# A change to a kernel

A Trainium2 kernel in raw Bass. Each change is traced through the code before it is run; then its result is given, and at the end why.

## The inputs

From the reference program:

~~~python
kernel_name = 'mk_adaln_d1_jaxref_r8_ed7e6e'
~~~

The reference program's inputs, by name, type and shape:

~~~text
L0_attn_x: float32 [16, 512, 128]
L0_attn_norm_g: float32 [128]
L0_attn_norm_b: float32 [128]
L0_attn_f_Win: float32 [512, 128]
L0_attn_f_convw: float32 [256, 1, 4]
L0_attn_f_convb: float32 [256]
L0_attn_f_Wx: float32 [40, 256]
L0_attn_f_Wdt: float32 [256, 8]
L0_attn_f_bdt: float32 [256]
L0_attn_f_Alog: float32 [256, 16]
L0_attn_f_D: float32 [256]
L0_attn_f_Wout: float32 [128, 256]
L0_attn_b_Win: float32 [512, 128]
L0_attn_b_convw: float32 [256, 1, 4]
L0_attn_b_convb: float32 [256]
L0_attn_b_Wx: float32 [40, 256]
L0_attn_b_Wdt: float32 [256, 8]
L0_attn_b_bdt: float32 [256]
L0_attn_b_Alog: float32 [256, 16]
L0_attn_b_D: float32 [256]
L0_attn_b_Wout: float32 [128, 256]
L0_ffn_gate_w: float32 [128, 8]
L0_ffn_ew1: float32 [8, 128, 256]
L0_ffn_ew2: float32 [8, 128, 256]
L0_ffn_ew3: float32 [8, 256, 128]
L0_ffn_sw1: float32 [128, 256]
L0_ffn_sw2: float32 [128, 256]
L0_ffn_sw3: float32 [256, 128]
L0_c: float32 [16, 128]
L0_wmod: float32 [128, 768]
~~~

## The kernel

This version passes the check below. Parts that the changes do not touch are left out, as marked.

~~~python
import concourse.bass as bass
from concourse import mybir
from contextlib import ExitStack
NB, T, D = 16, 512, 128
P = 128
NT = T // P
E = 2 * D
NH = E // P
N = 16
R = 8
TAPS = 4
NX = 8
NE = NX + 1
HID = 2 * D
EPS = 1e-5
STEPS = 2 * N
PAD = TAPS - 1
KINDS = 6
XN = 0
U, DTR, BCP, DT, Z, VT = 0, 2, 3, 4, 6, 8
PREP = 10
POSTF = 1 + 2 * PREP
PIECES = POSTF + NH
POSTB, PROJ, H2T, GATE, DOWN = 0, 2, 3, 4, 5
PREP_SLOT = (20, 4)
U_AT, DTR_AT, DT_AT, Z_AT, V_AT, VT_AT = 0, 3, 4, 6, 7, 8
LN_SLOT, XN_SLOT, RES_SLOT = 14, 19, 19
POST_F_SLOT = 17
POSTB_SLOT, PROJ_SLOT, FX_SLOT, LN3_SLOT, H2T_SLOT, GATE_SLOT = 1, 4, 5, 6, 8, 9
UP_SLOT, DOWN_SLOT = 9, 13
def piece(d, kind, half=0):
    return 1 + PREP * d + kind + half
def up_at(slot):
    k = slot - UP_SLOT
    return k if 0 <= k < 2 * NE else None
def down_at(slot):
    e, odd = divmod(slot - DOWN_SLOT, 2)
    return e if 0 <= e < NE and not odd else None
ORDER = [NX] + list(range(NX))
def adaln_mamba_moe(nc, t, out):
    f32, u32 = mybir.dt.float32, mybir.dt.uint32
    ALU, ACT = mybir.AluOpType, mybir.ActivationFunctionType
    ctx = ExitStack()
    with ctx:
        def sb(name, shape, dt=f32):
            return ctx.enter_context(nc.sbuf_tensor(name, shape, dt))
        def ps(name, shape):
            return ctx.enter_context(nc.psum_tensor(name, shape, f32))
        def sem(name):
            return ctx.enter_context(nc.semaphore(name))
        ident = sb("ident", [P, P])
# ... lines 52 to 59 left out
        wcT = [sb(f"wcT{d}", [D, NH, TAPS, P]) for d in range(2)]
        wzT = [sb(f"wzT{d}", [D, NH, P]) for d in range(2)]
        wxT = [sb(f"wxT{d}", [P, NH, R + 2 * N]) for d in range(2)]
        wdtT = [sb(f"wdtT{d}", [R, NH, P]) for d in range(2)]
# ... lines 64 to 88 left out
        th = sb("th", [P, 2, T])
        u = [sb(f"u{d}", [P, NH, T]) for d in range(2)]
        zs = [sb(f"zs{d}", [P, NH, T]) for d in range(2)]
        dtr = sb("dtr", [R, T])
        bc = [sb(f"bc{d}", [P, NT, 2 * N]) for d in range(2)]
        xb = sb("xb", [P, NH, T])
        ab = sb("ab", [P, NH, T])
        dt_ = [sb(f"dt{d}", [P, NH, T]) for d in range(2)]
        v = xb
        vT = [sb(f"vT{d}", [P, NT, E]) for d in range(2)]
        bt = sb("bt", [P, 2, NT, E])
        a = [sb(f"a{d}", [P, 2, NH, T]) for d in range(2)]
        h = sb("h", [P, 2, NH, T])
        acc = [sb(f"acc{d}", [P, NT, E]) for d in range(2)]
        def part(buf, rows, lo, shape):
            flat = buf.rearrange("p a b c -> p (a b c)") if len(buf.shape) == 4 else buf.rearrange("p a b -> p (a b)")
            size = 1
            for k in shape:
                size *= k
            flat = flat[0:rows, lo:lo + size]
            if len(shape) == 1:
                return flat
            if len(shape) == 2:
                return flat.rearrange("p (a b) -> p a b", b=shape[1])
            return flat.rearrange("p (a b c) -> p a b c", b=shape[1], c=shape[2])
        win_tap = [part(bt[:, :, :, :], P, d * NH * TAPS * D, [NH, TAPS, D]) for d in range(2)]
# ... lines 115 to 144 left out
        act = sb("act", [P, 2, 2, T])
        facc = sb("facc", [P, NT, D])
        osb = sb("osb", [P, NT, D])
        psB = ps("psB", [P, NH * T])
        psH = ps("psH", [P, NT * E])
        psP = ps("psP", [P, T])
        F0 = ps("F0", [P, T])
        F1 = ps("F1", [P, T])
        F2 = ps("F2", [P, T])
        mod_dram = nc.dram_tensor("mod_table", (NB, KINDS * D), f32, kind="Internal").ap()
        loaded = sem("loaded")
        const_ok = sem("const_ok")
        ident_ok = sem("ident_ok")
        taps_ok = sem("taps_ok")
        wt_tr = sem("wt_tr")
        wt_ev = sem("wt_ev")
# ... lines 161 to 173 left out
        pP_full = sem("pP_full")
        pP_free = sem("pP_free")
        th_s = sem("th_s")
        silu_s = sem("silu_s")
        sp_s = sem("sp_s")
        dt_s = sem("dt_s")
        v_s = sem("v_s")
        bt_s = sem("bt_s")
        pB_full = sem("pB_full")
        a_s = sem("a_s")
        h_s = sem("h_s")
        pH_full = sem("pH_full")
# ... lines 186 to 207 left out
        GATES = 13
        GATE_D = 6
        LOADS = 16 * 29
        MOD_STEPS = 12
        CONSTS = 8
        block = ctx.enter_context(nc.Block())
        def wait(eng, s, value):
            if not (isinstance(value, int) and value <= 0):
                eng.wait_ge(s, value)
        def passes(eng, body):
            body(0, True, False, False)
            body(1, True, True, False)
            with eng.Fori(2, NB - 1) as b:
                body(b, True, True, False)
            body(NB - 1, True, True, True)
            body(NB, False, True, True)
        @block.sync
        def _(sp):
# ... lines 226 to 257 left out
            def load(b):
                wait(sp, rN_s, 2 * b)
                sp.dma_start(x[:, :, :], t["x"][bass.ds(b, 1)].rearrange("a (k p) d -> p (a k) d", p=P))\
                    .then_inc(x_in, 16)
                row = mod_dram[bass.ds(b, 1), 0:3 * D].broadcast_to([P, 3 * D])
                sp.dma_start(modA[:, :, :].rearrange("p k d -> p (k d)"), row).then_inc(modA_in, 16)
            load(0)
            def body(b, scan, ffn, last):
                if ffn:
                    fb = b - 1
                    wait(sp, o_s, 2 * fb)
                    row = mod_dram[bass.ds(fb, 1), 2 * D:6 * D].broadcast_to([P, 4 * D])
                    sp.dma_start(modF[:, :, :].rearrange("p k d -> p (k d)"), row).then_inc(modF_in, 16)
                if scan and not last:
                    load(b + 1)
                if ffn:
                    sp.wait_ge(o_s, 2 * fb + 2)
                    sp.dma_start(out[bass.ds(fb, 1)].rearrange("a (k p) d -> p (a k) d", p=P), osb[:, :, :])\
                        .then_inc(out_d, 16)
            passes(sp, body)
            sp.wait_ge(out_d, 16 * NB)
        @block.gpsimd
        def _(pool):
# ... lines 281 to 285 left out
            g.iota(iota8[:, :], pattern=[[1, NX]], base=0, channel_multiplier=0,
                   allow_small_or_imprecise_dtypes=True).then_inc(const_ok, 1)
            g.memset(mhalf[:, :], -0.5).then_inc(const_ok, 1)
            def over_tiles(row):
                return row.unsqueeze(1).broadcast_to([P, NT, D])
            def bmul(step, d, n):
                wait(pool, pB_full, step - 1)
                if n == 0:
                    wait(pool, pP_free, PIECES * bmul.b + piece(d, VT, 1) + 1)
                g.tensor_tensor(bt[:, n % 2, :, :], vT[d][:, :, :],
                                bc[d][:, :, n:n + 1].broadcast_to([P, NT, E]), ALU.mult).then_inc(bt_s, 1)
            def rsqrt(dst, src):
                return g.tensor_tensor(dst, src, mhalf[:, :], ALU.pow)
            def norms(b, slot):
                if slot == LN_SLOT:
                    if isinstance(b, int) and b == 0:
                        pool.wait_ge(const_ok, CONSTS)
                    pool.wait_ge(lnA, 20 * b + 10)
                    rsqrt(rstd[:, :], stat[:, :, 3]).then_inc(rstdA, 1)
                if slot == LN_SLOT + 2:
                    pool.wait_ge(zA, 8 * b + 4)
                    pool.wait_ge(modA_in, 16 * b + 16)
                    wait(pool, pP_full, PIECES * (b - 1) + XN + 1)
                    g.tensor_tensor(xn[:, :, :], z1[:, :, :], over_tiles(modA[:, 1, :]), ALU.mult).then_inc(h1_s, 1)
                    pool.wait_ge(h1_s, 2 * b + 1)
                    g.tensor_tensor(z1[:, :, :], xn[:, :, :], over_tiles(modA[:, 0, :]), ALU.add).then_inc(h1_s, 1)
                if slot == LN_SLOT + 3:
                    pool.wait_ge(lnA, 20 * b + 20)
                    rsqrt(rstd[:, :], stat[:, :, 3]).then_inc(rstdA, 1)
                if slot == RES_SLOT:
                    wait(pool, rC_s, b)
                    g.tensor_tensor(rN[:, :, :], z1[:, :, :], over_tiles(modA[:, 2, :]), ALU.mult).then_inc(rN_s, 1)
                    pool.wait_ge(rN_s, 2 * b + 1)
                    pool.wait_ge(x_in, 16 * b + 16)
                    g.tensor_tensor(rN[:, :, :], rN[:, :, :], x[:, :, :], ALU.add).then_inc(rN_s, 1)
            def make_v(b, d):
                pool.wait_ge(dt_s, 2 * b + d + 1)
                wait(pool, pP_full, PIECES * (b - 1) + piece(1, VT, 1) + 1 if d == 0
                     else PIECES * b + piece(0, VT, 1) + 1)
                g.tensor_tensor(v[:, :, :], u[d][:, :, :], dt_[d][:, :, :], ALU.mult).then_inc(v_s, 1)
            def gate_y(b, d, half):
                if d == 0:
                    pool.wait_ge(pP_free, PIECES * b + POSTF + half + 1)
                    wait(pool, F2_full, (DOWN + NE) * (b - 1) + PROJ + 1)
                else:
                    pool.wait_ge(F2_free, (DOWN + 1) * b + POSTB + half + 1)
                g.tensor_tensor(yg[d][:, half, :], yt[d][:, :], zs[d][:, half, :], ALU.mult).then_inc(yg_s[d], 1)
            def ffn_side(fb, slot):
                if slot - POSTB_SLOT in (1, 2):
                    gate_y(fb, 1, slot - POSTB_SLOT - 1)
                if slot == FX_SLOT:
                    pool.wait_ge(F2_free, (DOWN + 1) * fb + PROJ + 1)
                    pool.wait_ge(rC_s, fb + 1)
                    wait(pool, o_s, 2 * fb)
                    g.tensor_tensor(x2[:, :, :], fx[:, :, :], rC[:, :, :], ALU.add).then_inc(x2_s, 1)
                if slot == LN3_SLOT:
                    pool.wait_ge(lnF, 10 * fb + 10)
                    rsqrt(rstdF[:, :], statF[:, :, 3]).then_inc(rstdF_s, 1)
                if slot == LN3_SLOT + 1:
                    pool.wait_ge(zF_s, NT * fb + NT)
                    g.tensor_tensor(fx[:, :, :], zF[:, :, :], over_tiles(modF[:, 2, :]), ALU.mult).then_inc(h2_s, 1)
                    pool.wait_ge(h2_s, 2 * fb + 1)
                    g.tensor_tensor(zF[:, :, :], fx[:, :, :], over_tiles(modF[:, 1, :]), ALU.add).then_inc(h2_s, 1)
                k = up_at(slot - 2)
                if k is not None:
                    at = 2 * NE * fb + k
                    pool.wait_ge(pf_s, at + 1)
                    pool.wait_ge(F1_free, at + 1)
                    wait(pool, F2_full, (DOWN + NE) * fb + DOWN + k // 2 - 1 if k >= 4 else (DOWN + NE) * fb)
                    g.tensor_tensor(act[:, k // 2 % 2, k % 2, :], pf[:, k % 2, :], gf[:, k % 3, :], ALU.mult)\
                        .then_inc(act_s, 1)
                if slot == STEPS - 1:
                    pool.wait_ge(facc_s, NX * NT * fb + NX * NT)
                    g.tensor_tensor(fx[:, :, :], facc[:, :, :], over_tiles(modF[:, 3, :]), ALU.mult).then_inc(o_s, 1)
                    pool.wait_ge(o_s, 2 * fb + 1)
                    wait(pool, out_d, 16 * fb)
                    g.tensor_tensor(osb[:, :, :], fx[:, :, :], x2[:, :, :], ALU.add).then_inc(o_s, 1)
            def side(b, slot, prep_b, prep_f, post_f):
                if post_f and slot - POST_F_SLOT in (1, 2):
                    gate_y(b, 0, slot - POST_F_SLOT - 1)
                if prep_f is not None:
                    norms(prep_f, slot)
                    if slot == PREP_SLOT[0] + V_AT:
                        make_v(prep_f, 0)
                if prep_b and slot == PREP_SLOT[1] + V_AT:
                    make_v(b, 1)
            for slot in range(STEPS):
                side(-1, slot, False, 0, False)
            bmul.b = 0
            bmul(0, 0, 0)
            def body(b, scan, ffn, last):
                for slot in range(STEPS):
                    if scan:
                        nxt = slot + 1
                        if nxt < STEPS:
                            bmul.b = b
                            bmul(STEPS * b + nxt, nxt // N, nxt % N)
                        elif not last:
                            bmul.b = b + 1
                            bmul(STEPS * b + nxt, 0, 0)
                    if scan:
                        side(b, slot, True, None if last else b + 1, True)
                    if ffn:
                        ffn_side(b - 1, slot)
            passes(pool, body)
        @block.scalar
        def _(act_e):
# ... lines 393 to 398 left out
            for d in range(2):
                s.activation(aneg[d][:, :, :], aneg[d][:, :, :], ACT.Copy, scale=-1.0).then_inc(halved, 1)
                s.activation(convb[d][:, :], convb[d][:, :], ACT.Copy, scale=0.5).then_inc(halved, 1)
            s.activation(w3[:, :, :, :], w3[:, :, :, :], ACT.Copy, scale=0.5).then_inc(halved, 1)
            for d in range(2):
                act_e.wait_ge(wt_tr, d + 1)
                s.activation(wcT[d][:, :, :, :], psB[:, 0:NH * TAPS * P], ACT.Copy).then_inc(wt_ev, 1)
                s.activation(wzT[d][:, :, :], psH[:, 0:NH * P], ACT.Copy).then_inc(wt_ev, 1)
                s.activation(wxT[d][:, :, :], psH[:, 2 * P:4 * P].rearrange("p (k c) -> p k c", c=P)[:, :, 0:R + 2 * N],
                             ACT.Copy).then_inc(wt_ev, 1)
                s.activation(wdtT[d][:, :, :], psH[0:R, 4 * P:6 * P], ACT.Copy).then_inc(wt_ev, 1)
                s.activation(woutT[d][:, :, :], psH[:, 6 * P:8 * P], ACT.Copy).then_inc(wt_ev, 1)
            act_e.wait_ge(c_step, 3)
            s.activation(cT[:, :], F0[:, 0:NB], ACT.Copy).then_inc(c_step, 1)
            act_e.wait_ge(halved, 7)
            def exps(step, b, d, n):
                wait(act_e, h_s, step - 1)
                if n == 0:
                    act_e.wait_ge(dt_s, 2 * b + d + 1)
                lo, hi = (1, T) if d == 0 else (0, T - 1)
                for half in range(NH):
                    s.activation(a[d][:, n % 2, half, lo:hi], dt_[d][:, half, lo:hi], ACT.Exp,
                                 scale=aneg[d][:, half, n:n + 1]).then_inc(a_s, 1)
            def take(b, pos):
                act_e.wait_ge(pP_full, PIECES * b + pos + 1)
            def silu(b, d, kind, half):
                k = 8 * b + 4 * d + (0 if kind == U else 2) + half
                take(b, piece(d, kind, half))
                wait(act_e, silu_s, k - 1)
                if kind == U:
                    s.activation(xh[:, half, :], psP[:, :], ACT.Identity, scale=0.5,
                                 bias=convb[d][:, half:half + 1]).then_inc(pP_free, 1)
                else:
                    s.activation(xh[:, half, :], psP[:, :], ACT.Copy, scale=0.5).then_inc(pP_free, 1)
                act_e.wait_ge(pP_free, PIECES * b + piece(d, kind, half) + 1)
                s.activation(th[:, half, :], xh[:, half, :], ACT.Tanh).then_inc(th_s, 1)
            def prep(b, d, k):
                if k - U_AT in (0, 1):
                    silu(b, d, U, k - U_AT)
                if k == DTR_AT:
                    take(b, piece(d, DTR))
                    s.activation(dtr[:, :], psP[0:R, :], ACT.Copy).then_inc(pP_free, 1)
                    take(b, piece(d, BCP))
                    s.activation(bc[d][:, :, :], psP[:, 0:NT * 2 * N], ACT.Copy).then_inc(pP_free, 1)
                if k - DT_AT in (0, 1):
                    half = k - DT_AT
                    q = 5 * (2 * b + d)
                    take(b, piece(d, DT, half))
                    wait(act_e, dt_s, 2 * b + d)
                    wait(act_e, pP_free, PIECES * b + piece(0, VT, 1) + 1 if d else PIECES * (b - 1) + piece(1, VT, 1) + 1)
                    s.activation(xb[:, half, :], psP[:, :], ACT.Identity,
                                 bias=bdt[d][:, half:half + 1]).then_inc(pP_free, 1)
                    act_e.wait_ge(pP_free, PIECES * b + piece(d, DT, half) + 1)
                    s.activation(ab[:, half, :], xb[:, half, :], ACT.Abs).then_inc(sp_s, 1)
                    act_e.wait_ge(sp_s, q + 2 * half + 1)
                    s.activation(ab[:, half, :], ab[:, half, :], ACT.Exp, scale=-1.0).then_inc(sp_s, 1)
                    if half == 1:
                        act_e.wait_ge(sp_s, q + 4)
                        s.activation(ab[:, :, :], ab[:, :, :], ACT.Ln, bias=1.0).then_inc(sp_s, 1)
                if k - VT_AT in (0, 1):
                    half = k - VT_AT
                    take(b, piece(d, VT, half))
                    s.activation(vT[d][:, :, half * P:half * P + P], psP[:, :].rearrange("p (k c) -> p k c", c=P),
                                 ACT.Copy).then_inc(pP_free, 1)
                if k - Z_AT in (0, 1):
                    silu(b, d, Z, k - Z_AT)
            def side(b, slot, prep_b, prep_f):
                if prep_f is not None:
                    if slot == XN_SLOT:
                        take(prep_f, XN)
                        s.activation(xnT[:, PAD:PAD + T], psP[:, :], ACT.Identity, scale=norm[:, 0:1],
                                     bias=norm[:, 1:2]).then_inc(pP_free, 1)
                    prep(prep_f, 0, slot - PREP_SLOT[0])
                if prep_b:
                    prep(b, 1, slot - PREP_SLOT[1])
            def ffn_side(fb, slot):
                if slot == H2T_SLOT:
                    act_e.wait_ge(F2_full, (DOWN + NE) * fb + H2T + 1)
                    s.activation(h2T[:, :], F2[:, :], ACT.Copy).then_inc(F2_free, 1)
                if slot == GATE_SLOT + 2:
                    act_e.wait_ge(gate_s, GATES * fb + GATE_D)
                    s.activation(ge[:, :], gd[:, :], ACT.Exp).then_inc(ge_s, 1)
                k = up_at(slot)
                if k is not None:
                    at = 2 * NE * fb + k
                    act_e.wait_ge(F0_full, at + 1)
                    wait(act_e, pf_s, at - 1)
                    s.activation(tf[:, k % 2, :], F0[:, :], ACT.Tanh, scale=0.5).then_inc(F0_free, 1)
                    s.activation(hf[:, k % 2, :], F0[:, :], ACT.Copy).then_inc(F0_free, 1)
                    act_e.wait_ge(F1_full, at + 1)
                    wait(act_e, act_s, at - 2)
                    s.activation(gf[:, k % 3, :], F1[:, :], ACT.Copy).then_inc(F1_free, 1)
                if down_at(slot) == 0:
                    act_e.wait_ge(F2_full, (DOWN + NE) * fb + DOWN + 1)
                    wait(act_e, o_s, 2 * fb)
                    s.activation(facc[:, :, :], F2[:, :], ACT.Copy).then_inc(F2_free, 1)
# ... lines 495 to 498 left out
            def body(b, scan, ffn, last):
                for slot in range(STEPS):
                    nxt = slot + 1
                    if scan and nxt < STEPS:
                        exps(STEPS * b + nxt, b, nxt // N, nxt % N)
                    elif scan and not last:
                        exps(STEPS * b + nxt, b + 1, 0, 0)
                    if scan:
                        if slot == FX_SLOT + 2:
                            wait(act_e, x2_s, b)
                            act_e.wait_ge(rN_s, 2 * b + 2)
                            s.activation(rC[:, :, :], rN[:, :, :], ACT.Copy).then_inc(rC_s, 1)
                        side(b, slot, True, None if last else b + 1)
                    if ffn:
                        ffn_side(b - 1, slot)
            passes(act_e, body)
        @block.vector
        def _(dve):
            w = nc.vector
            w.memset(xnT[:, 0:PAD], 0.0).then_inc(const_ok, 1)
            w.memset(xnT[:, PAD + T:], 0.0).then_inc(const_ok, 1)
            for ring in range(2):
                w.memset(a[0][:, ring, :, 0:1], 0.0).then_inc(const_ok, 1)
                w.memset(a[1][:, ring, :, T - 1:T], 0.0).then_inc(const_ok, 1)
            dve.wait_ge(loaded, LOADS)
            for d in range(2):
                for half in range(NH):
                    for j in range(TAPS):
                        w.tensor_scalar(win_tap[d][:, half, j, :], win_nat[d][:, half, :],
                                        convw[d][:, half, j:j + 1], None, ALU.mult).then_inc(taps_ok, 1)
            dve.wait_ge(c_step, 1)
            w.scalar_tensor_tensor(c_silu[:, :], c_th[:, :], 1.0, c_nat[:, :], ALU.add, ALU.mult).then_inc(c_step, 1)
# ... lines 531 to 540 left out
            w.tensor_scalar(gabs[:, :, :], gabs[:, :, :], 0.25, None, ALU.max).then_inc(mod_v, 1)
            w.tensor_scalar(gsgn[:, :, :], gsgn[:, :, :], -1.0, None, ALU.add).then_inc(mod_v, 1)
            dve.wait_ge(mod_v, KINDS + 4)
            for k in range(2):
                w.tensor_tensor(mod[:, 2 + 3 * k, :], gsgn[:, k, :], gabs[:, k, :], ALU.mult).then_inc(mod_v, 1)
            dve.wait_ge(mod_v, MOD_STEPS)
            def scan(step, d, n):
                dve.wait_ge(pB_full, step + 1)
                dve.wait_ge(a_s, NH * (step + 1))
                wait(dve, pH_full, step - 1)
                order = slice(None) if d == 0 else slice(None, None, -1)
                w.tensor_tensor_scan(h[:, n % 2, :, :].rearrange("p k t -> p (k t)")[:, order],
                                     a[d][:, n % 2, :, :].rearrange("p k t -> p (k t)")[:, order],
                                     psB[:, order], 0.0, ALU.mult, ALU.add).then_inc(h_s, 1)
            def read_out(step, d, n, b):
                dve.wait_ge(pH_full, step + 1)
                wait(dve, acc_s, NT * step)
                if n == 0:
                    if d == 0:
                        wait(dve, pP_full, PIECES * (b - 1) + POSTF + NH)
                    else:
                        wait(dve, F2_full, (DOWN + NE) * (b - 1) + POSTB + NH)
                for i in range(NT):
                    dst, src = acc[d][:, i, :], psH[:, i * E:i * E + E]
                    c = bc[d][:, i, N + n:N + n + 1]
                    if n == 0:
                        w.tensor_scalar(dst, src, c, None, ALU.mult).then_inc(acc_s, 1)
                    else:
                        w.scalar_tensor_tensor(dst, src, c, dst, ALU.mult, ALU.add).then_inc(acc_s, 1)
            def statistics(x_, st_, stat_, sig, q):
                for i in range(NT):
# ... lines 572 to 583 left out
            def normalize(dst, x_, stat_, rstd_, sig):
                for i in range(NT):
                    w.tensor_scalar(dst[:, i, :], x_[:, i, :], stat_[:, i, 2:3], rstd_[:, i:i + 1],
                                    ALU.subtract, ALU.mult).then_inc(sig, 1)
            def norms(b, slot):
                if slot == LN_SLOT:
                    dve.wait_ge(x_in, 16 * b + 16)
                    wait(dve, zA, 8 * b)
                    statistics(x, st, stat, lnA, 20 * b)
                if slot == LN_SLOT + 1:
                    dve.wait_ge(rstdA, 2 * b + 1)
                    wait(dve, rN_s, 2 * b)
                    normalize(z1, x, stat, rstd, zA)
                if slot == LN_SLOT + 3:
                    dve.wait_ge(h1_s, 2 * b + 2)
                    dve.wait_ge(zA, 8 * b + 4)
                    statistics(z1, st, stat, lnA, 20 * b + 10)
                if slot == LN_SLOT + 4:
                    dve.wait_ge(rstdA, 2 * b + 2)
                    normalize(xn, z1, stat, rstd, zA)
            def silu(b, d, kind, half):
                k = 8 * b + 4 * d + (0 if kind == U else 2) + half
                dve.wait_ge(th_s, k + 1)
                wait(dve, yg_s[d], NH * b)
                dst = (u if kind == U else zs)[d][:, half, :]
                w.scalar_tensor_tensor(dst, th[:, half, :], 1.0, xh[:, half, :], ALU.add, ALU.mult).then_inc(silu_s, 1)
            def prep(b, d, k):
                if k - U_AT in (1, 2):
                    silu(b, d, U, k - U_AT - 1)
                if k == DT_AT + 2:
                    dve.wait_ge(sp_s, 5 * (2 * b + d) + 5)
                    w.scalar_tensor_tensor(dt_[d][:, :, :], xb[:, :, :], 0.0, ab[:, :, :], ALU.max, ALU.add)\
                        .then_inc(dt_s, 1)
                if k - Z_AT in (1, 2):
                    silu(b, d, Z, k - Z_AT - 1)
            def skip_add(b, d, half):
                if d == 0:
                    dve.wait_ge(pP_full, PIECES * b + POSTF + half + 1)
                    src, sig = psP, pP_free
                else:
                    dve.wait_ge(F2_full, (DOWN + NE) * b + POSTB + half + 1)
                    src, sig = F2, F2_free
                wait(dve, yg_s[d], NH * b + half)
                w.scalar_tensor_tensor(yt[d][:, :], u[d][:, half, :], skip[d][:, half:half + 1], src[:, :],
                                       ALU.mult, ALU.add).then_inc(sig, 1)
# ... lines 629 to 701 left out
            def side(b, slot, prep_b, prep_f, post_f):
                if post_f and slot in (POST_F_SLOT, POST_F_SLOT + 1):
                    skip_add(b, 0, slot - POST_F_SLOT)
                if prep_f is not None:
                    norms(prep_f, slot)
                    prep(prep_f, 0, slot - PREP_SLOT[0])
                if prep_b:
                    prep(b, 1, slot - PREP_SLOT[1])
            for slot in range(STEPS):
                side(-1, slot, False, 0, False)
            dve.wait_ge(const_ok, CONSTS)
            def body(b, scan_, ffn, last):
                for slot in range(STEPS):
                    step = STEPS * b + slot
                    if scan_:
                        scan(step, slot // N, slot % N)
                    if slot > 0 and scan_:
                        read_out(step - 1, (slot - 1) // N, (slot - 1) % N, b)
                    elif slot == 0 and ffn:
                        read_out(step - 1, 1, N - 1, b - 1)
                    if scan_:
                        side(b, slot, True, None if last else b + 1, True)
                    if ffn:
                        ffn_side(b - 1, slot)
            passes(dve, body)
        @block.tensor
        def _(pe):
# ... lines 729 to 731 left out
            for d in range(2):
                pe.wait_ge(taps_ok, NH * TAPS * (d + 1))
                if d:
                    pe.wait_ge(wt_ev, 5)
                for half in range(NH):
                    for j in range(TAPS):
                        col = (half * TAPS + j) * P
                        m.transpose(psB[:, col:col + P], win_tap[d][:, half, j, :], ident[:, :])
                    m.transpose(psH[:, half * P:half * P + P], win_nat[d][:, NH + half, :], ident[:, :])
                    k = R + 2 * N
                    m.transpose(psH[:, (2 + half) * P:(2 + half) * P + k], wx_nat[d][:, half * P:half * P + P],
# ... lines 743 to 750 left out
            m.matmul(F0[0:NB, :], cT[:, :], wmod[:, 0:T], start=True, stop=True)
            m.matmul(F1[0:NB, 0:2 * D], cT[:, :], wmod[:, T:KINDS * D], start=True, stop=True).then_inc(mod_mm, 1)
            pe.wait_ge(mod_v, KINDS)
            pe.wait_ge(wt_ev, 10)
            pe.wait_ge(halved, 7)
            def tr_b(step, n):
                pe.wait_ge(bt_s, step + 1)
                wait(pe, h_s, step)
                for half in range(NH):
                    for i in range(NT):
                        last = m.transpose(psB[:, half * T + i * P:half * T + i * P + P],
                                           bt[:, n % 2, i, half * P:half * P + P], ident[:, :])
                last.then_inc(pB_full, 1)
            def tr_h(step, n):
                pe.wait_ge(h_s, step + 1)
                wait(pe, acc_s, NT * step)
                for i in range(NT):
                    for half in range(NH):
                        last = m.transpose(psH[:, i * E + half * P:i * E + half * P + P],
                                           h[:, n % 2, half, i * P:i * P + P], ident[:, :])
                last.then_inc(pH_full, 1)
            def prep(b, d, k):
                def open_piece(kind, half=0):
                    wait(pe, pP_free, PIECES * b + piece(d, kind, half))
                if k - U_AT in (0, 1):
                    k -= U_AT
                    open_piece(U, k)
                    for j in range(TAPS):
                        lo = j if d == 0 else 2 * PAD - j
                        last = m.matmul(psP[:, :], wcT[d][:, k, j, :], xnT[:, lo:lo + T],
                                        start=(j == 0), stop=(j == TAPS - 1))
                    last.then_inc(pP_full, 1)
                    return
                if k == DTR_AT:
                    pe.wait_ge(silu_s, 8 * b + 4 * d + 2)
                    open_piece(DTR)
                    for half in range(NH):
                        last = m.matmul(psP[0:R, :], wxT[d][:, half, 0:R], u[d][:, half, :],
                                        start=(half == 0), stop=(half == NH - 1))
                    last.then_inc(pP_full, 1)
                    open_piece(BCP)
                    for i in range(NT):
                        for half in range(NH):
                            last = m.matmul(psP[:, i * 2 * N:(i + 1) * 2 * N], u[d][:, half, i * P:i * P + P],
                                            wxT[d][:, half, R:R + 2 * N], start=(half == 0), stop=(half == NH - 1))
                    last.then_inc(pP_full, 1)
                if k - DT_AT in (0, 1):
                    open_piece(DT, k - DT_AT)
                    m.matmul(psP[:, :], wdtT[d][:, k - DT_AT, :], dtr[:, :], start=True, stop=True).then_inc(pP_full, 1)
                if k - VT_AT in (0, 1):
                    pe.wait_ge(v_s, 2 * b + d + 1)
                    open_piece(VT, k - VT_AT)
                    for i in range(NT):
                        last = m.transpose(psP[:, i * P:i * P + P], v[:, k - VT_AT, i * P:i * P + P], ident[:, :])
                    last.then_inc(pP_full, 1)
                if k - Z_AT in (0, 1):
                    open_piece(Z, k - Z_AT)
                    m.matmul(psP[:, :], wzT[d][:, k - Z_AT, :], xnT[:, PAD:PAD + T], start=True, stop=True)\
                        .then_inc(pP_full, 1)
            def side(b, slot, prep_b, prep_f, post_f):
                if post_f and slot in (POST_F_SLOT, POST_F_SLOT + 1):
                    half = slot - POST_F_SLOT
                    pe.wait_ge(acc_s, NT * (STEPS * b + N))
                    wait(pe, pP_free, PIECES * b + POSTF + half)
                    for i in range(NT):
                        last = m.transpose(psP[:, i * P:i * P + P], acc[0][:, i, half * P:half * P + P], ident[:, :])
                    last.then_inc(pP_full, 1)
                if prep_f is not None:
                    if slot == XN_SLOT:
                        pe.wait_ge(zA, 8 * prep_f + 8)
                        wait(pe, pP_free, PIECES * prep_f)
                        for i in range(NT):
                            last = m.transpose(psP[:, i * P:i * P + P], xn[:, i, :], ident[:, :])
                        last.then_inc(pP_full, 1)
                    prep(prep_f, 0, slot - PREP_SLOT[0])
                if prep_b:
                    prep(b, 1, slot - PREP_SLOT[1])
            def ffn_side(fb, slot):
                free = (DOWN + 1) * fb
                if slot - POSTB_SLOT in (0, 1):
                    half = slot - POSTB_SLOT
                    if half == 0:
                        pe.wait_ge(acc_s, NT * (STEPS * fb + STEPS))
                        wait(pe, facc_s, NX * NT * fb)
                    else:
                        pe.wait_ge(F2_free, free + POSTB + half)
                    for i in range(NT):
                        last = m.transpose(F2[:, i * P:i * P + P], acc[1][:, i, half * P:half * P + P], ident[:, :])
                    last.then_inc(F2_full, 1)
                k = up_at(slot)
                if k is not None:
                    x_, half = ORDER[k // 2], k % 2
                    at = 2 * NE * fb + k
                    if k == 0:
                        pe.wait_ge(F2_free, free + H2T + 1)
                    wait(pe, F0_free, 2 * at)
                    m.matmul(F0[:, :], w1[:, x_, half * P:half * P + P], h2T[:, :], start=True, stop=True)\
                        .then_inc(F0_full, 1)
                    wait(pe, F1_free, at)
                    m.matmul(F1[:, :], w2[:, x_, half * P:half * P + P], h2T[:, :], start=True, stop=True)\
                        .then_inc(F1_full, 1)
# ... lines 852 to 888 left out
            def body(b, scan_, ffn, last):
                for slot in range(STEPS):
                    step = STEPS * b + slot
                    if scan_:
                        tr_b(step, slot % N)
                    if ffn:
                        ffn_side(b - 1, slot)
                    if (slot > 0 and scan_) or (slot == 0 and ffn):
                        tr_h(step - 1, (slot - 1) % N)
                    if ffn:
                        ffn_late(b - 1, slot)
                    if scan_:
                        side(b, slot, True, None if last else b + 1, True)
            passes(pe, body)
_NAMES = {
# ... lines 904 to 907 left out
_DIR = ["Win", "convw", "convb", "Wx", "Wdt", "bdt", "Alog", "D", "Wout"]
def kernel(**inputs):
# ... lines 910 to 915 left out
    def given(name):
        arr = _np.ascontiguousarray(inputs[name])
        arrays[f"in_{name}"] = arr
        return nc.dram_tensor(f"in_{name}", arr.shape, _mybir.dt.from_np(arr.dtype), kind="ExternalInput").ap()
# ... lines 920 to 922 left out
    out = nc.dram_tensor("out_x", (NB, T, D), _mybir.dt.float32, kind="ExternalOutput").ap()
# ... lines 924 to 927 left out
~~~

## The check

Each version is built for the chip and then run in the instruction-level simulator with its race detector on. The run must end, and the outputs must be finite and agree with the reference within bounds. A version can fail by a data race, a semaphore race, a deadlock, NaN or inf, wrong values, a read of memory that it has not written, or a refusal by the build. The simulator fills memory that was never written with NaN and refuses most reads of bytes that still belong to an earlier tile. The race detector takes semaphore waits and drains, with what follows from them, as order. Queue order serves between TensorE's matmuls and transposes, except in the row-tile case below; on another engine it does not order a compute instruction's write after an earlier compute instruction's read, whatever the distance. It also counts as data races, when nothing orders them, two engines on one PSUM bank and 32-partition quadrant, reads included; two matmuls from different row tiles of one tiling mode into one bank and quadrant; and two Pool instructions in which different Q7 cores both read or both write the same 16 partitions, the cores being counted from each operand's start partition. A wait on an engine's compute instruction covers its earlier compute instructions. Most reads of SBUF or PSUM bytes last written under another tensor's name are refused, padding included.

## Change 1, to the kernel above

~~~diff
--- before.py
+++ after.py
@@ -17,13 +17,13 @@
 PAD = TAPS - 1
 KINDS = 6
 XN = 0
-U, DTR, BCP, DT, Z, VT = 0, 2, 3, 4, 6, 8
-PREP = 10
+U, XD, CP, DT, Z = 0, 2, 3, 4, 6
+PREP = 8
 POSTF = 1 + 2 * PREP
 PIECES = POSTF + NH
 POSTB, PROJ, H2T, GATE, DOWN = 0, 2, 3, 4, 5
 PREP_SLOT = (20, 4)
-U_AT, DTR_AT, DT_AT, Z_AT, V_AT, VT_AT = 0, 3, 4, 6, 7, 8
+U_AT, XD_AT, DT_AT, Z_AT, V_AT = 0, 3, 4, 6, 7
 LN_SLOT, XN_SLOT, RES_SLOT = 14, 19, 19
 POST_F_SLOT = 17
 POSTB_SLOT, PROJ_SLOT, FX_SLOT, LN3_SLOT, H2T_SLOT, GATE_SLOT = 1, 4, 5, 6, 8, 9
@@ -89,15 +89,15 @@
         th = sb("th", [P, 2, T])
         u = [sb(f"u{d}", [P, NH, T]) for d in range(2)]
         zs = [sb(f"zs{d}", [P, NH, T]) for d in range(2)]
-        dtr = sb("dtr", [R, T])
-        bc = [sb(f"bc{d}", [P, NT, 2 * N]) for d in range(2)]
+        xd = sb("xd", [R + N, T])
+        cc = [sb(f"cc{d}", [P, NT, N]) for d in range(2)]
         xb = sb("xb", [P, NH, T])
         ab = sb("ab", [P, NH, T])
         dt_ = [sb(f"dt{d}", [P, NH, T]) for d in range(2)]
-        v = xb
-        vT = [sb(f"vT{d}", [P, NT, E]) for d in range(2)]
-        bt = sb("bt", [P, 2, NT, E])
-        a = [sb(f"a{d}", [P, 2, NH, T]) for d in range(2)]
+        v = [sb(f"v{d}", [P, NH, T]) for d in range(2)]
+        bb = sb("bb", [P, 2, 2, T])
+        bt = sb("bt", [P, 2, NH, T])
+        zero = sb("zero", [P, NH, 1])
         h = sb("h", [P, 2, NH, T])
         acc = [sb(f"acc{d}", [P, NT, E]) for d in range(2)]
         def part(buf, rows, lo, shape):
@@ -145,12 +145,13 @@
         act = sb("act", [P, 2, 2, T])
         facc = sb("facc", [P, NT, D])
         osb = sb("osb", [P, NT, D])
-        psB = ps("psB", [P, NH * T])
+        psA = ps("psA", [P, NH * T])
         psH = ps("psH", [P, NT * E])
         psP = ps("psP", [P, T])
         F0 = ps("F0", [P, T])
         F1 = ps("F1", [P, T])
         F2 = ps("F2", [P, T])
+        b_dram = nc.dram_tensor("b_rows", (2, N, T), f32, kind="Internal").ap()
         mod_dram = nc.dram_tensor("mod_table", (NB, KINDS * D), f32, kind="Internal").ap()
         loaded = sem("loaded")
         const_ok = sem("const_ok")
@@ -178,8 +179,9 @@
         sp_s = sem("sp_s")
         dt_s = sem("dt_s")
         v_s = sem("v_s")
+        brow_out = sem("brow_out")
+        bb_in = [sem(f"bb_in{k}") for k in range(2)]
         bt_s = sem("bt_s")
-        pB_full = sem("pB_full")
         a_s = sem("a_s")
         h_s = sem("h_s")
         pH_full = sem("pH_full")
@@ -209,7 +211,7 @@
         GATE_D = 6
         LOADS = 16 * 29
         MOD_STEPS = 12
-        CONSTS = 8
+        CONSTS = 5
         block = ctx.enter_context(nc.Block())
         def wait(eng, s, value):
             if not (isinstance(value, int) and value <= 0):
@@ -261,8 +263,38 @@
                     .then_inc(x_in, 16)
                 row = mod_dram[bass.ds(b, 1), 0:3 * D].broadcast_to([P, 3 * D])
                 sp.dma_start(modA[:, :, :].rearrange("p k d -> p (k d)"), row).then_inc(modA_in, 16)
+            def rows_out(b, d):
+                sp.wait_ge(pP_free, PIECES * b + piece(d, XD) + 1)
+                sp.dma_start(b_dram[d], xd[R:R + N, :]).then_inc(brow_out, 16)
+            def rows_in(b, d, pair):
+                used = 2 * (N * b + N * d // 2 + pair - 1)
+                if pair == 0:
+                    sp.wait_ge(brow_out, 16 * (2 * b + d + 1))
+                wait(sp, bt_s, used)
+                src = b_dram[d, 2 * pair:2 * pair + 2, :].rearrange("n t -> (n t)").unsqueeze(0)
+                sp.dma_start(bb[:, pair % 2, :, :].rearrange("p n t -> p (n t)"), src.broadcast_to([P, 2 * T]))\
+                    .then_inc(bb_in[pair % 2], 16)
             load(0)
+            rows_out(0, 0)
+            rows_in(0, 0, 0)
+            rows_in(0, 0, 1)
             def body(b, scan, ffn, last):
+                for slot in range(STEPS):
+                    if scan and slot == PREP_SLOT[1] + XD_AT + 1:
+                        rows_out(b, 1)
+                    if scan and not last and slot == PREP_SLOT[0] + XD_AT + 1:
+                        rows_out(b + 1, 0)
+                    if slot % 2 == 0:
+                        step = slot + 4
+                        if scan and step < STEPS:
+                            rows_in(b, step // N, step % N // 2)
+                        elif scan and not last:
+                            rows_in(b + 1, 0, (step - STEPS) // 2)
+                    if slot == 0:
+                        early(b, scan, ffn, last)
+                    if slot == STEPS - 1:
+                        late(b, scan, ffn, last)
+            def early(b, scan, ffn, last):
                 if ffn:
                     fb = b - 1
                     wait(sp, o_s, 2 * fb)
@@ -270,7 +302,9 @@
                     sp.dma_start(modF[:, :, :].rearrange("p k d -> p (k d)"), row).then_inc(modF_in, 16)
                 if scan and not last:
                     load(b + 1)
+            def late(b, scan, ffn, last):
                 if ffn:
+                    fb = b - 1
                     sp.wait_ge(o_s, 2 * fb + 2)
                     sp.dma_start(out[bass.ds(fb, 1)].rearrange("a (k p) d -> p (a k) d", p=P), osb[:, :, :])\
                         .then_inc(out_d, 16)
@@ -289,11 +323,14 @@
             def over_tiles(row):
                 return row.unsqueeze(1).broadcast_to([P, NT, D])
             def bmul(step, d, n):
-                wait(pool, pB_full, step - 1)
+                wait(pool, h_s, step - 1)
                 if n == 0:
-                    wait(pool, pP_free, PIECES * bmul.b + piece(d, VT, 1) + 1)
-                g.tensor_tensor(bt[:, n % 2, :, :], vT[d][:, :, :],
-                                bc[d][:, :, n:n + 1].broadcast_to([P, NT, E]), ALU.mult).then_inc(bt_s, 1)
+                    pool.wait_ge(v_s, bmul.unit)
+                if n % 2 == 0:
+                    pool.wait_ge(bb_in[n // 2 % 2], 64 * bmul.unit + 16 * (n // 4) - 48)
+                g.tensor_tensor(bt[:, n % 2, :, :], v[d][:, :, :],
+                                bb[:, n // 2 % 2, n % 2, :].unsqueeze(1).broadcast_to([P, NH, T]),
+                                ALU.mult).then_inc(bt_s, 1)
             def rsqrt(dst, src):
                 return g.tensor_tensor(dst, src, mhalf[:, :], ALU.pow)
             def norms(b, slot):
@@ -320,9 +357,8 @@
                     g.tensor_tensor(rN[:, :, :], rN[:, :, :], x[:, :, :], ALU.add).then_inc(rN_s, 1)
             def make_v(b, d):
                 pool.wait_ge(dt_s, 2 * b + d + 1)
-                wait(pool, pP_full, PIECES * (b - 1) + piece(1, VT, 1) + 1 if d == 0
-                     else PIECES * b + piece(0, VT, 1) + 1)
-                g.tensor_tensor(v[:, :, :], u[d][:, :, :], dt_[d][:, :, :], ALU.mult).then_inc(v_s, 1)
+                wait(pool, bt_s, STEPS * (b - 1) + N * (d + 1))
+                g.tensor_tensor(v[d][:, :, :], u[d][:, :, :], dt_[d][:, :, :], ALU.mult).then_inc(v_s, 1)
             def gate_y(b, d, half):
                 if d == 0:
                     pool.wait_ge(pP_free, PIECES * b + POSTF + half + 1)
@@ -371,17 +407,17 @@
                     make_v(b, 1)
             for slot in range(STEPS):
                 side(-1, slot, False, 0, False)
-            bmul.b = 0
+            bmul.unit = 1
             bmul(0, 0, 0)
             def body(b, scan, ffn, last):
                 for slot in range(STEPS):
                     if scan:
                         nxt = slot + 1
                         if nxt < STEPS:
-                            bmul.b = b
+                            bmul.unit = 2 * b + 1 + nxt // N
                             bmul(STEPS * b + nxt, nxt // N, nxt % N)
                         elif not last:
-                            bmul.b = b + 1
+                            bmul.unit = 2 * b + 3
                             bmul(STEPS * b + nxt, 0, 0)
                     if scan:
                         side(b, slot, True, None if last else b + 1, True)
@@ -402,7 +438,7 @@
             s.activation(w3[:, :, :, :], w3[:, :, :, :], ACT.Copy, scale=0.5).then_inc(halved, 1)
             for d in range(2):
                 act_e.wait_ge(wt_tr, d + 1)
-                s.activation(wcT[d][:, :, :, :], psB[:, 0:NH * TAPS * P], ACT.Copy).then_inc(wt_ev, 1)
+                s.activation(wcT[d][:, :, :, :], psA[:, 0:NH * TAPS * P], ACT.Copy).then_inc(wt_ev, 1)
                 s.activation(wzT[d][:, :, :], psH[:, 0:NH * P], ACT.Copy).then_inc(wt_ev, 1)
                 s.activation(wxT[d][:, :, :], psH[:, 2 * P:4 * P].rearrange("p (k c) -> p k c", c=P)[:, :, 0:R + 2 * N],
                              ACT.Copy).then_inc(wt_ev, 1)
@@ -412,12 +448,14 @@
             s.activation(cT[:, :], F0[:, 0:NB], ACT.Copy).then_inc(c_step, 1)
             act_e.wait_ge(halved, 7)
             def exps(step, b, d, n):
-                wait(act_e, h_s, step - 1)
+                wait(act_e, h_s, step)
+                lo, hi, first = (1, T, 0) if d == 0 else (0, T - 1, T - 1)
+                decay = psA[:, :].rearrange("p (k t) -> p k t", t=T)
                 if n == 0:
                     act_e.wait_ge(dt_s, 2 * b + d + 1)
-                lo, hi = (1, T) if d == 0 else (0, T - 1)
+                    s.activation(decay[:, :, first:first + 1], zero[:, :, :], ACT.Copy).then_inc(a_s, 1)
                 for half in range(NH):
-                    s.activation(a[d][:, n % 2, half, lo:hi], dt_[d][:, half, lo:hi], ACT.Exp,
+                    s.activation(decay[:, half, lo:hi], dt_[d][:, half, lo:hi], ACT.Exp,
                                  scale=aneg[d][:, half, n:n + 1]).then_inc(a_s, 1)
             def take(b, pos):
                 act_e.wait_ge(pP_full, PIECES * b + pos + 1)
@@ -435,17 +473,17 @@
             def prep(b, d, k):
                 if k - U_AT in (0, 1):
                     silu(b, d, U, k - U_AT)
-                if k == DTR_AT:
-                    take(b, piece(d, DTR))
-                    s.activation(dtr[:, :], psP[0:R, :], ACT.Copy).then_inc(pP_free, 1)
-                    take(b, piece(d, BCP))
-                    s.activation(bc[d][:, :, :], psP[:, 0:NT * 2 * N], ACT.Copy).then_inc(pP_free, 1)
+                if k == XD_AT:
+                    take(b, piece(d, XD))
+                    wait(act_e, brow_out, 16 * (2 * b + d))
+                    s.activation(xd[:, :], psP[0:R + N, :], ACT.Copy).then_inc(pP_free, 1)
+                    take(b, piece(d, CP))
+                    s.activation(cc[d][:, :, :], psP[:, 0:NT * N], ACT.Copy).then_inc(pP_free, 1)
                 if k - DT_AT in (0, 1):
                     half = k - DT_AT
                     q = 5 * (2 * b + d)
                     take(b, piece(d, DT, half))
                     wait(act_e, dt_s, 2 * b + d)
-                    wait(act_e, pP_free, PIECES * b + piece(0, VT, 1) + 1 if d else PIECES * (b - 1) + piece(1, VT, 1) + 1)
                     s.activation(xb[:, half, :], psP[:, :], ACT.Identity,
                                  bias=bdt[d][:, half:half + 1]).then_inc(pP_free, 1)
                     act_e.wait_ge(pP_free, PIECES * b + piece(d, DT, half) + 1)
@@ -455,11 +493,6 @@
                     if half == 1:
                         act_e.wait_ge(sp_s, q + 4)
                         s.activation(ab[:, :, :], ab[:, :, :], ACT.Ln, bias=1.0).then_inc(sp_s, 1)
-                if k - VT_AT in (0, 1):
-                    half = k - VT_AT
-                    take(b, piece(d, VT, half))
-                    s.activation(vT[d][:, :, half * P:half * P + P], psP[:, :].rearrange("p (k c) -> p k c", c=P),
-                                 ACT.Copy).then_inc(pP_free, 1)
                 if k - Z_AT in (0, 1):
                     silu(b, d, Z, k - Z_AT)
             def side(b, slot, prep_b, prep_f):
@@ -517,9 +550,7 @@
             w = nc.vector
             w.memset(xnT[:, 0:PAD], 0.0).then_inc(const_ok, 1)
             w.memset(xnT[:, PAD + T:], 0.0).then_inc(const_ok, 1)
-            for ring in range(2):
-                w.memset(a[0][:, ring, :, 0:1], 0.0).then_inc(const_ok, 1)
-                w.memset(a[1][:, ring, :, T - 1:T], 0.0).then_inc(const_ok, 1)
+            w.memset(zero[:, :, :], 0.0).then_inc(const_ok, 1)
             dve.wait_ge(loaded, LOADS)
             for d in range(2):
                 for half in range(NH):
@@ -544,14 +575,14 @@
             for k in range(2):
                 w.tensor_tensor(mod[:, 2 + 3 * k, :], gsgn[:, k, :], gabs[:, k, :], ALU.mult).then_inc(mod_v, 1)
             dve.wait_ge(mod_v, MOD_STEPS)
-            def scan(step, d, n):
-                dve.wait_ge(pB_full, step + 1)
-                dve.wait_ge(a_s, NH * (step + 1))
+            def scan(step, d, n, unit):
+                dve.wait_ge(a_s, NH * (step + 1) + unit)
+                dve.wait_ge(bt_s, step + 1)
                 wait(dve, pH_full, step - 1)
                 order = slice(None) if d == 0 else slice(None, None, -1)
-                w.tensor_tensor_scan(h[:, n % 2, :, :].rearrange("p k t -> p (k t)")[:, order],
-                                     a[d][:, n % 2, :, :].rearrange("p k t -> p (k t)")[:, order],
-                                     psB[:, order], 0.0, ALU.mult, ALU.add).then_inc(h_s, 1)
+                w.tensor_tensor_scan(h[:, n % 2, :, :].rearrange("p k t -> p (k t)")[:, order], psA[:, order],
+                                     bt[:, n % 2, :, :].rearrange("p k t -> p (k t)")[:, order],
+                                     0.0, ALU.mult, ALU.add).then_inc(h_s, 1)
             def read_out(step, d, n, b):
                 dve.wait_ge(pH_full, step + 1)
                 wait(dve, acc_s, NT * step)
@@ -562,7 +593,7 @@
                         wait(dve, F2_full, (DOWN + NE) * (b - 1) + POSTB + NH)
                 for i in range(NT):
                     dst, src = acc[d][:, i, :], psH[:, i * E:i * E + E]
-                    c = bc[d][:, i, N + n:N + n + 1]
+                    c = cc[d][:, i, n:n + 1]
                     if n == 0:
                         w.tensor_scalar(dst, src, c, None, ALU.mult).then_inc(acc_s, 1)
                     else:
@@ -714,7 +745,7 @@
                 for slot in range(STEPS):
                     step = STEPS * b + slot
                     if scan_:
-                        scan(step, slot // N, slot % N)
+                        scan(step, slot // N, slot % N, 2 * b + 1 + slot // N)
                     if slot > 0 and scan_:
                         read_out(step - 1, (slot - 1) // N, (slot - 1) % N, b)
                     elif slot == 0 and ffn:
@@ -736,7 +767,7 @@
                 for half in range(NH):
                     for j in range(TAPS):
                         col = (half * TAPS + j) * P
-                        m.transpose(psB[:, col:col + P], win_tap[d][:, half, j, :], ident[:, :])
+                        m.transpose(psA[:, col:col + P], win_tap[d][:, half, j, :], ident[:, :])
                     m.transpose(psH[:, half * P:half * P + P], win_nat[d][:, NH + half, :], ident[:, :])
                     k = R + 2 * N
                     m.transpose(psH[:, (2 + half) * P:(2 + half) * P + k], wx_nat[d][:, half * P:half * P + P],
@@ -753,14 +784,6 @@
             pe.wait_ge(mod_v, KINDS)
             pe.wait_ge(wt_ev, 10)
             pe.wait_ge(halved, 7)
-            def tr_b(step, n):
-                pe.wait_ge(bt_s, step + 1)
-                wait(pe, h_s, step)
-                for half in range(NH):
-                    for i in range(NT):
-                        last = m.transpose(psB[:, half * T + i * P:half * T + i * P + P],
-                                           bt[:, n % 2, i, half * P:half * P + P], ident[:, :])
-                last.then_inc(pB_full, 1)
             def tr_h(step, n):
                 pe.wait_ge(h_s, step + 1)
                 wait(pe, acc_s, NT * step)
@@ -781,28 +804,22 @@
                                         start=(j == 0), stop=(j == TAPS - 1))
                     last.then_inc(pP_full, 1)
                     return
-                if k == DTR_AT:
+                if k == XD_AT:
                     pe.wait_ge(silu_s, 8 * b + 4 * d + 2)
-                    open_piece(DTR)
+                    open_piece(XD)
                     for half in range(NH):
-                        last = m.matmul(psP[0:R, :], wxT[d][:, half, 0:R], u[d][:, half, :],
+                        last = m.matmul(psP[0:R + N, :], wxT[d][:, half, 0:R + N], u[d][:, half, :],
                                         start=(half == 0), stop=(half == NH - 1))
                     last.then_inc(pP_full, 1)
-                    open_piece(BCP)
+                    open_piece(CP)
                     for i in range(NT):
                         for half in range(NH):
-                            last = m.matmul(psP[:, i * 2 * N:(i + 1) * 2 * N], u[d][:, half, i * P:i * P + P],
-                                            wxT[d][:, half, R:R + 2 * N], start=(half == 0), stop=(half == NH - 1))
+                            last = m.matmul(psP[:, i * N:(i + 1) * N], u[d][:, half, i * P:i * P + P],
+                                            wxT[d][:, half, R + N:R + 2 * N], start=(half == 0), stop=(half == NH - 1))
                     last.then_inc(pP_full, 1)
                 if k - DT_AT in (0, 1):
                     open_piece(DT, k - DT_AT)
-                    m.matmul(psP[:, :], wdtT[d][:, k - DT_AT, :], dtr[:, :], start=True, stop=True).then_inc(pP_full, 1)
-                if k - VT_AT in (0, 1):
-                    pe.wait_ge(v_s, 2 * b + d + 1)
-                    open_piece(VT, k - VT_AT)
-                    for i in range(NT):
-                        last = m.transpose(psP[:, i * P:i * P + P], v[:, k - VT_AT, i * P:i * P + P], ident[:, :])
-                    last.then_inc(pP_full, 1)
+                    m.matmul(psP[:, :], wdtT[d][:, k - DT_AT, :], xd[0:R, :], start=True, stop=True).then_inc(pP_full, 1)
                 if k - Z_AT in (0, 1):
                     open_piece(Z, k - Z_AT)
                     m.matmul(psP[:, :], wzT[d][:, k - Z_AT, :], xnT[:, PAD:PAD + T], start=True, stop=True)\
@@ -889,8 +906,6 @@
             def body(b, scan_, ffn, last):
                 for slot in range(STEPS):
                     step = STEPS * b + slot
-                    if scan_:
-                        tr_b(step, slot % N)
                     if ffn:
                         ffn_side(b - 1, slot)
                     if (slot > 0 and scan_) or (slot == 0 and ffn):
~~~

### Trace

1. The hunks, in order.
- Constants: `PREP` 10→8, so `POSTF = 17`, `PIECES = 19`. The pieces are U 0-1, XD 2, CP 3, DT 4-5, Z 6-7.
- Buffers: `dtr`, `bc`, `vT`, `a` go; `xd`, `cc`, `v` (two), `bb`, `zero` arrive; `bt` becomes `[P, 2, NH, T]`.
- PSUM and DRAM: `psB` becomes `psA`; `b_dram` is new.
- Semaphores: `pB_full` goes; `brow_out` and `bb_in[0..1]` arrive; `CONSTS` becomes 5.
- SP: `rows_out`, `rows_in`, a slot loop, `early`, `late`.
- Pool: `bmul` reads `v` and `bb`; `make_v` waits on `bt_s`.
- ACT: exps write `psA`; XD and CP are evacuated; VT and one DT wait are removed.
- DVE: `zero` memset; the scan takes `psA` and `bt`; `read_out` uses `cc`.
- PE: `tr_b` and VT removed; XD and CP matmuls reshaped.

2. Piece numbering. The PE order in body b is U(d=1) at slots 4,5; XD and CP at 7; DT 8,9; Z 10,11; POSTF 17,18; XN of b+1 at 19; U(d=0) 20,21; XD, CP 23; DT 24,25; Z 26,27. Positions are XN 0, d=0 1..8, d=1 9..16, POSTF 17,18: 19 in all. `piece(1, Z, 1)` = 1+8+6+1 = 16. Each position gets one `pP_full` and one `pP_free`. `read_out` waits for 19(b-1)+19, which is exactly POSTF half 1 of b-1. The counts agree.

3. Constants and space. `const_ok` gets iota, mhalf, two xnT memsets and `zero`: 5. SBUF per partition loses 2+1+8+16 KiB and gains 2+0.5+8+8 KiB plus 8 bytes, so it shrinks. PSUM is 2+2+1+1+1+1 = 8 banks, as before. `bt` still holds 2048 elements, and `win_tap` covers 2·2·4·128 = 2048 under the same tensor name. The staging lines after `win_tap` are left out; the diff leaves them untouched.

4. Is `bb` loaded on time and with the right count? The prologue loads pairs 0 and 1. Slot 0 gives step 4, pair 2; slot 10 step 14, pair 7; slot 12 step 16, d=1 pair 0; slot 26 step 30, pair 7; slots 28 and 30 give b+1 pairs 0 and 1. Every pair appears once. Each `bb_in[k]` gets four DMAs, 64, per unit. For unit 1, n=0 the wait is 64-48 = 16; n=4: 32; n=14: 64; unit 2, n=0: 80, the fifth DMA. These match. Odd n follows the even n's wait on Pool.

5. Can a `bb` slot be overwritten early, or two DMAs share a count? `used = 2 * (N * b + N * d // 2 + pair - 1)` is 32b+16d+2·pair-2. Pair 2 of unit 1 waits for 2, so steps 0 and 1 of pair 0 are finished. d=1 pair 0 in b=0 waits for 14: steps 12,13 (pair 6, same slot) are done. Those bmuls come after their own `bb_in` wait, so the slot's earlier DMA reached its full count before the next is issued. The Trainium skill's DMA page warns about two in-flight DMAs on one semaphore; here each `bb_in[k]` has one at a time.

6. `b_dram` and `xd`. `rows_out(b, 1)` waits `pP_free` for XD, so `xd` is written. `rows_in` pair 0 waits `brow_out` 16(2b+d+1): 16 for the first, 32 for (0,1), 48 for (1,0); full increments. Could `rows_out` overwrite rows still being read? Its `pP_free` comes from ACT at slot 7 (or 23), after `wait(act_e, h_s, step)` of slot 8 (or 24). That scan waited `bt_s`, whose bmuls waited the `bb_in` of that direction's pair 7. Ordered. ACT rewrites `xd` after `brow_out` 16(2b+d), the preceding unit's store, and after `take`, which on the PE follows the earlier DT matmuls. Does DT on the PE see `xd`? `open_piece(DT)` waits for CP's evacuation, later than XD's.

7. SP in-order blocking. At slot 8 SP waits for XD(b,1). ACT reaches slot 7 needing scan 7, hence bmul 7, pair 3, issued at SP slot 2. At slot 24 the need is scan 23, pair 3 of d=1, issued at slot 18. Slot 28 waits `bt_s` 32b+30, and bmul 29 uses a pair issued at slot 24. `late` waits for `o_s` 2fb+2; Pool produces it at slot 31 after bmul 32b+32, whose pair 0 went out at slot 28. `early` waits for `rN_s` 2b+2, made in the previous body at slot 19, and `o_s` 2fb, made at its end. Before body 0, `rows_out(0, 0)` needs no SP work later than `load(0)`. `ffn_late` and part of `ffn_side` are unseen and unchanged. No cycle shows.

8. Single-buffered `psA`. `exps` waits `h_s` ≥ step, so scan step-1 has read. Scan waits `NH * (step + 1) + unit`: step 0: 2+1 = 3 (zero write, two Exps); step 15: 33; step 16: 34+2 = 36, against 33+3 = 36; step 32: 66+3 = 69, against two more per step and a third zero write. Right. The boundary column persists as zero for 16 steps, since Exps write only lo:hi. At the d change ACT rewrites column T-1 and then column 0, both behind an `h_s` wait from a scan that waited on ACT. So neither bank of `psA` is ever shared by ACT and DVE at once.

9. Is the setup read of `psA` on ACT (the `wcT` copy) ordered before the first zero write? Queue order is not enough. The PE waits `wt_ev` 10 before its prep, and ACT takes `pP_full` pieces from that prep, then `dt_s`. That chain orders it. `dt_s` also covers the DVE memset of `zero`. Lines 495-498 of ACT are left out; they carry the prologue.

10. `bt` and `v`. `bmul(step)` waits `h_s` ≥ step-1, so scan step-2 has read that ring half. `make_v(b,d)` waits `bt_s` ≥ 32(b-1)+16(d+1): (1,0) gives 16, (1,1) gives 32, the direction's last bmul. The units for `v_s` are 1 at the start, 2b+2 at n=16, 2b+3 for the next block; make_v runs at slots 11 and 27, before slots 15 and 31.

11. Waits removed. The DT wait protected `v = xb`; now `xb` is read by ACT's Abs and by the DVE op that raises `dt_s`, and `wait(act_e, dt_s, 2 * b + d)` stands. `dt_` and `u` are rewritten by DVE after scans that waited `bt_s`, and that Pool increment follows the earlier make_v. `cc[0]` is rewritten at slot 23 behind `h_s` 32b+24, a scan after read_out 15; `cc[1]` at slot 7 similarly. `tr_b`'s waits guarded only `psB`/`bt`; `tr_h` keeps `h_s` and `acc_s`.

12. Legality and values. The scan has one PSUM input and one SBUF input, both starting at partition 0. ACT writes fp32 into PSUM, each Exp within one bank. `xd[R:R+N, :]` starts at partition 8 but is read only by DMA. `wxT` columns 0:24 are dt and B, 24:40 are C, used as `cc[..., n]`. CP groups open one after another on disjoint columns, so a start's clearing of bits loses no data. v·B in channel-by-time layout feeds the same recurrence, with both operands reversed for d=1.

13. Weighing. No printed count, buffer reuse or queue order breaks. The riskiest new access is the per-step ACT write of the single `psA` that DVE scans, closed by `wait(act_e, h_s, step)` together with `dve.wait_ge(a_s, NH * (step + 1) + unit)`. Next is the DRAM row rewrite, closed only through a transitive chain. The forecast is a pass, with residual risk in the unseen staging lines.

Verdict before the run: it passes the check (chance of passing: 85 in 100).

### Result

The version passed the check.

## Why change 1 passed

A near version failed with a semaphore race:

~~~text
SemaphoreRace: Pool (I-375) waits for semaphore $127 bb_in >= 16, which can be met by SP (I-89) (incremented it to 16) and also by SP (I-90) (incremented it to 32): on hardware the wait may pass after either.
~~~

From that version to this one:

~~~diff
--- before.py
+++ after.py
@@ -181,5 +181,5 @@
         v_s = sem("v_s")
         brow_out = sem("brow_out")
-        bb_in = sem("bb_in")
+        bb_in = [sem(f"bb_in{k}") for k in range(2)]
         bt_s = sem("bt_s")
         a_s = sem("a_s")
@@ -268,11 +268,11 @@
                 sp.dma_start(b_dram[d], xd[R:R + N, :]).then_inc(brow_out, 16)
             def rows_in(b, d, pair):
-                step = STEPS * b + N * d + 2 * pair
+                used = 2 * (N * b + N * d // 2 + pair - 1)
                 if pair == 0:
                     sp.wait_ge(brow_out, 16 * (2 * b + d + 1))
-                wait(sp, bt_s, step - 2)
+                wait(sp, bt_s, used)
                 src = b_dram[d, 2 * pair:2 * pair + 2, :].rearrange("n t -> (n t)").unsqueeze(0)
                 sp.dma_start(bb[:, pair % 2, :, :].rearrange("p n t -> p (n t)"), src.broadcast_to([P, 2 * T]))\
-                    .then_inc(bb_in, 16)
+                    .then_inc(bb_in[pair % 2], 16)
             load(0)
             rows_out(0, 0)
@@ -328,5 +328,5 @@
                     pool.wait_ge(v_s, bmul.unit)
                 if n % 2 == 0:
-                    pool.wait_ge(bb_in, 8 * (step + 2))
+                    pool.wait_ge(bb_in[n // 2 % 2], 64 * bmul.unit + 16 * (n // 4) - 48)
                 g.tensor_tensor(bt[:, n % 2, :, :], v[d][:, :, :],
                                 bb[:, n // 2 % 2, n % 2, :].unsqueeze(1).broadcast_to([P, NH, T]),
~~~

The easiest place to break was the completion count of the row broadcasts. The prologue issues `rows_in(0, 0, 0)` and `rows_in(0, 0, 1)` with no `bt_s` wait, because `used` is -2 and 0, so both DMAs can be in flight at once.

In the near version both did `.then_inc(bb_in, 16)`, while Pool waited `bb_in, 8 * (step + 2)`, which is 16 at step 0. The message names this: SP (I-89) brings the semaphore to 16 and SP (I-90) to 32, so the wait may pass after either. I-89 and I-90 are likely pairs 0 and 1.

Here `.then_inc(bb_in[pair % 2], 16)` gives each half of `bb` its own semaphore. `wait(sp, bt_s, used)` keeps one DMA in flight on each: pair 2 needs `bt_s` 2, so steps 0 and 1 ran, and step 0 had already waited for 16 on `bb_in[0]`. Each half gets four DMAs per unit. The wait `64 * bmul.unit + 16 * (n // 4) - 48` therefore gives 16, 32, 48, 64 in unit 1 and 80 at the start of unit 2.

The deciding rule is the message's own; the Trainium skill's DMA page says the same, one semaphore per in-flight slot. The single `psA` is held by `wait(act_e, h_s, step)` and the scan's `a_s` wait.

On a chip. No chip run of this version is shown, and a pass in the simulator leaves that open.

The trace in hindsight. The forecast was right. Step 5 decided it: "each `bb_in[k]` has one at a time" is the property the near version lacked, and step 4 supplied the matching counts. Recounted: `used` is 32b+16d+2·pair-2, giving 14 for d=1 pair 0 of b=0; the scan's thresholds are 3, 33, 36 and 69 at steps 0, 15, 16 and 32; there are 19 pieces. The pass settles for the simulator the doubts over `psA`, the `b_dram` chain of step 6 and SP blocking in step 7. Step 3 leaned on unprinted staging lines, step 7 on the unseen `ffn_late` and part of `ffn_side`, and step 9 placed the ACT prologue in omitted lines by inference.

To carry over. When a change streams data into a two-slot buffer by DMA, check that slots whose loads can be in flight together, and which are waited for one at a time, have separate semaphores and that a reload is issued only after a consumer that waited for that slot's previous full count; then recount the thresholds per slot.
